# Transformer layer with position-corrected self-attention, cross-attention and feed-forward block

A Trainium2 kernel in raw Bass, and a series of changes to it. Each change is traced through the code, then its result is given.

The attention part runs G = 128 pairs, eight per head, and each pair g covers two blocks of 128 queries. In `body(g)` the tensor engine computes logits into `Sc`, transposes `probs` through a two-slot `ring`, sums the outputs and turns the previous pair's `halves` into `turns`. The scalar engine takes the exponentials, empties the ring slots, stores the projected `qk` and `V` of later heads and scales `turns` by `rsum` into `attn`. The vector engine builds the window corrections, maxima, row sums and reciprocals, gpsimd helps with the correction table, and the sync queue moves queries, keys and values. Counting semaphores such as `exp_done`, `slot_full`, `slot_out`, `scaled` and `rsum_done` order the engines, and each wait in a `body` names the total that the pair index implies.

## The inputs

The reference program's inputs, by name, type and shape:

~~~text
x: float32 [1, 2048, 256]
ctx_1024: float32 [1, 1601, 256]
L0_attn_Wq: float32 [256, 1024]
L0_attn_Wkv: float32 [256, 2048]
L0_attn_Wout: float32 [1024, 256]
L0_attn_b_out: float32 [256]
L0_attn_pos_emb: float32 [64, 64]
L0_xattn_Wq: float32 [256, 256]
L0_xattn_bq: float32 [256]
L0_xattn_Wk: float32 [256, 256]
L0_xattn_bk: float32 [256]
L0_xattn_Wv: float32 [256, 256]
L0_xattn_bv: float32 [256]
L0_xattn_Wo: float32 [256, 256]
L0_xattn_bo: float32 [256]
L0_ffn_U1: float32 [256, 64]
L0_ffn_V1: float32 [64, 1024]
L0_ffn_b1: float32 [1024]
L0_ffn_U2: float32 [1024, 64]
L0_ffn_V2: float32 [64, 256]
L0_ffn_b2: float32 [256]
~~~

## The kernel

This version passes the check below. Parts that the changes do not touch are left out, as marked.

~~~python
import concourse.bass as bass
from concourse import mybir
from contextlib import ExitStack
F32 = mybir.dt.float32
F32R = mybir.dt.float32r
I16 = mybir.dt.int16
I32 = mybir.dt.int32
ALU = mybir.AluOpType
ACT = mybir.ActivationFunctionType
AX = mybir.AxisListType
N, D = 2048, 256
H, C, T = 16, 64, 64
P = 128
NT = N // P
DC = D // P
BANK = 512
PAIRS = NT // 2
G = H * PAIRS
STEP = N // PAIRS
W = 176
BITS = 7
VW = C + 1
RND = 1.5 * 2.0 ** 23
TO_STEPS = 0.5 - 2.0 ** -23
TAIL = N - W
HALF = N // 2
QK = HALF + T
SATURATED = -(2.0 * (W - T + 1) - 1.0)
SLOTS0 = 8 + 2 * PAIRS - 4
SLOTS = 10
LATE_SLOTS = 8
WINDOW0, WINDOW1 = 3, 6
FIRST = 4
LASTP = G - PAIRS
LASTV = G - NT
M = 1601
MT = (M + P - 1) // P
MR = M - (MT - 1) * P
MB = [(b * BANK, min(BANK, M - b * BANK)) for b in range((M + BANK - 1) // BANK)]
EARLY = 5
def wait_apart(eng, sem, value, waited):
    eng.wait_ge(sem, value)
    eng.sem_inc(waited, 1)
def slots_before(g, late):
    if late:
        return SLOTS0 + SLOTS * LASTP + LATE_SLOTS * (g - LASTP)
    return SLOTS0 + SLOTS * g
# ... lines 48 to 71 left out
def attention(nc, A):
    x, Wq, Wkv, pos = A["x"], A["L0_attn_Wq"], A["L0_attn_Wkv"], A["L0_attn_pos_emb"]
    ident, attn, satmin, started, waited = A["ident"], A["attn"], A["satmin"], A["ident_ready"], A["waited"]
    with ExitStack() as ctx:
        def sb(name, shape, dt=F32):
            return ctx.enter_context(nc.sbuf_tensor(name, shape, dt))
        def pb(name, shape, dt=F32):
            return ctx.enter_context(nc.psum_tensor(name, shape, dt))
        def sem(name):
            return ctx.enter_context(nc.semaphore(name))
# ... lines 82 to 87 left out
        V = sb("V", [P, 4, NT, C])
# ... lines 89 to 163 left out
        UNIT = 3
        def queries(h, odd, block, unit=None):
            half = slice(0, C) if odd else slice(C, P)
            if unit is None:
                return qk[half, h % 2, int(odd), bass.ds(block // 2 * STEP, STEP)]
            return qk[half, h % 2, int(odd), bass.ds(block // 2 * STEP + unit * P, P)]
        SCANS = ["scan 0", "scan 1"]
        SC = len(SCANS)
        CHAIN = (["even"] + [f"mask {b}" for b in reversed(range(BITS))] + ["fractions"]
                 + [f"shift {b}" for b in reversed(range(1, BITS))]
                 + ["slopes", "last shift"])
        CH = len(CHAIN)
        @block.sync
        def _(sp):
# ... lines 178 to 181 left out
            for half in range(2):
                sp.dma_start(cut[half * C:(half + 1) * C, 0, 0:T], pos[:, :]).then_inc(pos_in, 16)
            def load_far(g, odd):
                h, t = g // PAIRS, g % PAIRS
                for i in range(2):
                    rows = slice(0, C) if i else slice(C, P)
                    sp.dma_start(q_far[rows, :], queries(h, odd, t, i)).then_inc(far_in, 16)
            def load_near(h):
                sp.dma_start(k_near[:, h % 2, 0:W], qk[C:P, h % 2, 1, HALF - W:HALF]).then_inc(k_near_in, 16)
            def load_now(g, odd):
                h, t = g // PAIRS, g % PAIRS
                sp.dma_start(q_now[0:C, :], queries(h, odd, t)).then_inc(now_in, 16)
                sp.dma_start(q_now[C:P, :], queries(h, odd, t)).then_inc(now_in, 16)
            def weights(h, values=True):
                for part in range(2):
# ... lines 197 to 204 left out
            def load_tile(g):
                sp.dma_start(xv[:, :, :], xT[:, :, bass.ds((g % NT) * P, P)]).then_inc(xv_in, 16)
# ... lines 207 to 218 left out
            def load_values(g):
                sp.dma_start(V_now[:, :, :], V[:, (g // PAIRS) % 4, :, :]).then_inc(v_in, 16)
            sp.wait_ge(slot_out, 8 + 2 * PAIRS)
            load_values(0)
            def body(g, odd, late=False, first=False, tile=True, far=True, head=False, near=False):
                base = slots_before(g, late)
                if far:
                    wait_apart(sp, near_full, g + 2, waited)
                    wait_apart(sp, slot_out, 8 + 2 * PAIRS if first else base - 4, waited)
                    load_far(g + 2, odd)
                if near:
                    wait_apart(sp, slot_out, base - 1, waited)
                    load_near(g // PAIRS + 1)
                if head:
                    wait_apart(sp, out_full, g, waited)
                    load_values(g)
                wait_apart(sp, bank_full, g * 4 + 4, waited)
                load_now(g + 1, not odd)
                if tile:
                    wait_apart(sp, slot_full, base + Slots().values + 1, waited)
                    load_tile(g + 1)
                if near:
                    wait_apart(sp, k_near_in, (g // PAIRS) * 16 + 32, waited)
            body(0, False, first=True)
            body(1, True, near=True)
            with sp.Fori(2, PAIRS, 2) as g:
                body(g, False)
                body(g + 1, True)
            weights(2)
            with sp.Fori(1, LASTV // PAIRS - 1) as h:
                body(h * PAIRS, False, head=True)
                body(h * PAIRS + 1, True, near=True)
                with sp.Fori(2, PAIRS, 2) as t:
                    body(h * PAIRS + t, False)
                    body(h * PAIRS + t + 1, True)
                weights(h + 2)
            body(LASTV - PAIRS, False, head=True)
            body(LASTV - PAIRS + 1, True, near=True)
            with sp.Fori(LASTV - PAIRS + 2, LASTV, 2) as g:
                body(g, False)
                body(g + 1, True)
            weights(H - 1, values=False)
            body(LASTV, False, tile=False, head=True)
            body(LASTV + 1, True, tile=False, near=True)
            with sp.Fori(LASTV + 2, LASTP, 2) as g:
                body(g, False, tile=False)
                body(g + 1, True, tile=False)
            sp.wait_ge(slot_full, slots_before(LASTP - 1, False) + Slots().values + 1)
            load_early(sp, A, A["ctx_in"])
            body(LASTP, False, late=True, tile=False, head=True)
            body(LASTP + 1, True, late=True, tile=False)
            with sp.Fori(LASTP + 2, G - 2, 2) as g:
                body(g, False, late=True, tile=False)
                body(g + 1, True, late=True, tile=False)
            body(G - 2, False, late=True, tile=False, far=False)
        @block.gpsimd
        def _(pool):
# ... lines 276 to 281 left out
            pool.wait_ge(consts, 4)
            for odd in range(2):
                of_q, of_k = (slice(0, C), slice(C, P)) if odd else (slice(C, P), slice(0, C))
                nc.gpsimd.memset(qk_scale[of_q, odd:odd + 1], C ** -0.5).then_inc(consts, 1)
                nc.gpsimd.memset(qk_scale[of_k, odd:odd + 1], 1.0).then_inc(consts, 1)
            def start_table(c):
                pool.wait_ge(near_out, c * 2 + 2)
                if not (isinstance(c, int) and c == 0):
                    wait_apart(pool, corr_done, c, waited)
                nc.gpsimd.tensor_copy(z[:, 0, :, :], near_table_in[:, :, :]).then_inc(z_in, 1)
# ... lines 292 to 297 left out
            products(0)
            with pool.Fori(1, G) as c:
                start_table(c)
                products(c)
        @block.scalar
        def _(act):
# ... lines 304 to 308 left out
            act.wait_ge(dve_consts, 5)
            def project(s, odd, base, k, alone=False):
                h, b = s // PAIRS, (s + 7) % PAIRS
                act.wait_ge(slot_full, base + k + 1)
                nc.scalar.activation(qk[:, h % 2, int(odd), bass.ds(b // 2 * STEP, STEP)], ring[k % 2][:, 0:STEP],
                                     ACT.Copy, scale=qk_scale[:, int(odd):int(odd) + 1])\
                    .then_inc(slot_out, 2 if alone else 1)
            def first_values(s, base):
# ... lines 317 to 320 left out
            def values(g, base, k):
                act.wait_ge(slot_full, base + k + 1)
                nc.scalar.activation(V[:, bass.ds((g // NT + 1) % 2 * 2, 2), g % NT, 0:C],
                                     ring[k % 2][:, 0:2 * C].rearrange("p (e c) -> p e c", c=C),
                                     ACT.Copy).then_inc(slot_out, 1)
            def near_tanh(c):
                act.wait_ge(near_full, c + 1)
                nc.scalar.activation(tanh[:, :, :],
                                     near_win, ACT.Tanh, scale=-0.5).then_inc(near_out, 1)
            def steps(c):
                act.wait_ge(near_out, c * 2 + 1)
                nc.scalar.activation(passed[:, :, :], tanh[:, :, :], ACT.Identity,
                                     bias=bias_one[:, :]).then_inc(step_in, 1)
            def positions(c):
                act.wait_ge(scanned, c * SC + SC)
                nc.scalar.activation(rnd[:, :, :], behind[:, :, :], ACT.Identity, scale=TO_STEPS,
                                     bias=bias_rnd[:, :]).then_inc(rounded, 1)
            def distances(c):
                act.wait_ge(rounded, c + 1)
                nc.scalar.activation(dist[:, :, :], rnd[:, :, :], ACT.Identity, scale=2.0,
                                     bias=bias_dist[:, :]).then_inc(dist_in, 1)
            def near_table(c, first=False):
                if not first:
                    wait_apart(act, z_in, c, waited)
                nc.scalar.activation(near_table_in[:, :, W - T:W], near_E, ACT.Copy).then_inc(near_out, 1)
            for s in range(PAIRS):
                project(s, s % 2 == 0, 8 + s * 2, 0)
                first_values(s, 8 + s * 2)
                if s == WINDOW0:
                    near_tanh(0)
                    near_table(0, first=True)
                    steps(0)
                    positions(0)
# ... lines 354 to 358 left out
            def transposed(u, base, slots, sets=range(4)):
                for s in sets:
                    k = slots[s]
                    act.wait_ge(slot_full, base + k + 1)
                    nc.scalar.activation(probsT[:, u, 4 * s:4 * s + 4, :],
                                         ring[k % 2][:, :].rearrange("p (t q) -> p t q", q=P),
                                         ACT.Copy).then_inc(slot_out, 1)
            def scale(g, u):
                h, t = g // PAIRS, g % PAIRS
                if u == 0:
                    act.wait_ge(rsum_done, g + 1)
                    wait_apart(act, turned, g + 1, waited)
                nc.scalar.activation(attn[:, t * 2 + u, bass.ds(h * C, C)], turns[:, u * C:(u + 1) * C], ACT.Copy,
                                     scale=rsum[:, u:u + 1]).then_inc(scaled, 1)
            def empty_halves(g):
                act.wait_ge(out_full, g + 1)
                nc.scalar.activation(halves[:, :, :], out[:, 0:2 * P].rearrange("p (u q) -> p u q", q=P),
                                     ACT.Copy).then_inc(halves_out, 1)
            def exp_half(g, u, half):
                if half == 0:
                    act.wait_ge(bias_ready, g * 2 + u + 1)
                cols = slice(half * 2 * BANK, (half + 1) * 2 * BANK)
                nc.scalar.activation(probs[:, u, cols], Sc[:, cols], ACT.Exp, bias=nbias[:, u:u + 1],
                                     accum_out=sums[:, u, half:half + 1]).then_inc(exp_done, 1)
            def body(g, odd, late=False, first=False, proj=True, val=True, far=True, near=True):
                base = slots_before(g, late)
                at = Slots()
                if near:
                    positions(g + 1)
                    distances(g + 1)
                if not first:
                    transposed(1, base, at.last)
                exp_half(g, 0, 0)
                exp_half(g, 0, 1)
                if not first:
                    empty_halves(g - 1)
                if far:
                    near_tanh(g + 2)
                    near_table(g + 2)
                    steps(g + 2)
                transposed(0, base, at.now)
                exp_half(g, 1, 0)
                if proj:
                    project(g + PAIRS, not odd, base, at.qk, alone=not val)
                if val:
                    values(g, base, at.values)
                exp_half(g, 1, 1)
                if not first:
                    scale(g - 1, 0)
                    scale(g - 1, 1)
            body(0, False, first=True)
            body(1, True)
            with act.Fori(2, LASTV, 2) as g:
                body(g, False)
                body(g + 1, True)
            with act.Fori(LASTV, LASTP, 2) as g:
                body(g, False, val=False)
                body(g + 1, True, val=False)
            with act.Fori(LASTP, G - 2, 2) as g:
                body(g, False, late=True, proj=False, val=False)
                body(g + 1, True, late=True, proj=False, val=False)
            body(G - 2, False, late=True, proj=False, val=False, far=False)
            body(G - 1, True, late=True, proj=False, val=False, far=False, near=False)
            base, at = slots_before(G, True), Slots()
            transposed(1, base, at.last)
            empty_halves(G - 1)
            scale(G - 1, 0)
            scale(G - 1, 1)
        @block.tensor
        def _(pe):
            pe.wait_ge(started, 2)
            for s in range(8):
                pe.wait_ge(x_in[s // 2], 16)
                if s >= 2:
                    pe.wait_ge(slot_out, s - 1)
                for j in range(4):
                    last = nc.tensor.transpose(ring[s % 2][:, j * P:(j + 1) * P],
                                               xs[:, s // 2 * 4 + j, s % 2 * P:(s % 2 + 1) * P],
                                               ident[:, :])
                last.then_inc(slot_full, 1)
            def project(s, odd, base, k, weights_at, alone=False):
                b = (s + 7) % PAIRS
                pe.wait_ge(w_in, weights_at)
                pe.wait_ge(slot_out, base + k - 1)
                at = 0 if odd else C
                for c in range(DC):
                    last = nc.tensor.matmul(ring[k % 2][:, 0:STEP], wqk[:, c, at:at + 2 * C],
                                            xT[:, c, bass.ds(b * STEP, STEP)],
                                            start=c == 0, stop=c == DC - 1)
                last.then_inc(slot_full, 2 if alone else 1)
            def project_values(s, base, k, ahead=False):
                if not ahead:
                    pe.wait_ge(xv_in, (s - PAIRS) * 16 + 16)
                pe.wait_ge(slot_out, base + k - 1)
                for i in range(2 if ahead else 1):
                    for c in range(DC):
                        tile = xT[:, c, (2 * s + i) * P:(2 * s + i + 1) * P] if ahead else xv[:, c, :]
                        last = nc.tensor.matmul(ring[k % 2][:, i * 2 * C:(i + 1) * 2 * C],
                                                tile, wv[:, c, :],
                                                start=c == 0, stop=c == DC - 1)
                last.then_inc(slot_full, 1)
            def window(c, par):
                pe.wait_ge(far_in, c * 32 + 32)
                for i in range(2):
                    rows = slice(0, C) if i else slice(C, P)
                    keys = k_near[:, par, :] if i else qk[C:P, par, 1, HALF - W:QK]
                    last = nc.tensor.matmul(rings[:, i, 0:W + T], q_far[rows, :], keys,
                                            start=True, stop=True)
# ... lines 467 to 469 left out
            for s in range(PAIRS):
# ... lines 471 to 479 left out
                if s == WINDOW1:
                    pe.wait_ge(slot_out, 8 + 2 * s + 2)
                    window(1, 0)
            def logits(par, u, half):
                cols = slice(half * BANK, (half + 1) * BANK)
                for r in range(2):
                    rows = slice(r * C, (r + 1) * C)
                    bank = half * 2 + r
                    last = nc.tensor.matmul(Sc[:, bank * BANK:(bank + 1) * BANK], q_now[rows, u * P:(u + 1) * P],
                                            qk[rows, par, r, cols], start=True, stop=True)
                last.then_inc(bank_full, 1)
            def transposes(u, base, slots, s):
                k = slots[s]
                pe.wait_ge(slot_out, base + k - 1)
                for j in range(4):
                    last = nc.tensor.transpose(ring[k % 2][:, j * P:(j + 1) * P],
                                               probs[:, u, (4 * s + j) * P:(4 * s + j + 1) * P], ident[:, :])
                last.then_inc(slot_full, 1)
            def outputs(g, base, slots, empty=True):
                if empty:
                    pe.wait_ge(halves_out, g)
                wait_apart(pe, v_in, g // PAIRS * 16 + 16, waited)
                for t in range(NT):
                    if t % 4 == 0:
                        pe.wait_ge(slot_out, base + slots[t // 4] + 1)
                    half = t % 2 * C
                    last = nc.tensor.matmul(out[half:half + C, 0:2 * P], V_now[:, token_tile(t), :],
                                            probsT[:, :, t, :], start=t < 2, stop=t >= NT - 2)
                last.then_inc(out_full, 1)
            def turns_of(g, evicted=True):
                pe.wait_ge(halves_out, g + 1)
                if evicted:
                    wait_apart(pe, scaled, g * 2, waited)
                for u in range(2):
                    last = nc.tensor.matmul(turns[:, u * C:(u + 1) * C], halves[:, u, :], fold[:, :],
                                            start=True, stop=True)
                last.then_inc(turned, 1)
            def body(g, odd, par, late=False, first=False, proj=True, val=True, far=True, far_par=None,
                     second=False):
                base = slots_before(g, late)
                at = Slots()
                pe.wait_ge(now_in, g * 32 + 32)
                if first:
                    pe.wait_ge(slot_out, 8 + 2 * PAIRS)
                if not first:
                    wait_apart(pe, exp_done, g * 4 - 1, waited)
                logits(par, 0, 0)
                if not first:
                    wait_apart(pe, exp_done, g * 4, waited)
                logits(par, 0, 1)
                if not first:
                    for n in range(4):
                        transposes(1, base, at.last, n)
                    outputs(g - 1, base, at.last, empty=not second)
                if far:
                    wait_apart(pe, slot_out, base + at.now[0], waited)
                    window(g + 2, par if far_par is None else far_par)
                wait_apart(pe, exp_done, g * 4 + 1, waited)
                logits(par, 1, 0)
                wait_apart(pe, exp_done, g * 4 + 2, waited)
                logits(par, 1, 1)
                if far:
                    wait_apart(pe, near_out, g * 2 + 6, waited)
                for n in range(4):
                    transposes(0, base, at.now, n)
                    if n == 1 and not first:
                        turns_of(g - 1, evicted=not second)
                if proj:
                    weights_at = (g // PAIRS) * 64 + 128 if val else H * 64 - 16
                    project(g + PAIRS, not odd, base, at.qk, weights_at, alone=not val)
                if val:
                    project_values(g + PAIRS, base, at.values)
            def head(at, par, start=0, **kw):
                with pe.Fori(start, PAIRS - 2, 2) as t:
                    body(at + t, False, par, **kw)
                    body(at + t + 1, True, par, **kw)
                if "late" in kw:
                    return
                body(at + PAIRS - 2, False, par, far_par=1 - par, **kw)
                body(at + PAIRS - 1, True, par, far_par=1 - par, **kw)
            body(0, False, 0, first=True)
            body(1, True, 0, second=True)
            head(0, 0, start=2)
            with pe.Fori(1, H - 3, 2) as h:
                head(h * PAIRS, 1)
                head(h * PAIRS + PAIRS, 0)
            head(LASTV - PAIRS, 1)
            head(LASTV, 0, val=False)
            head(LASTP, 1, late=True, proj=False, val=False)
            body(G - 2, False, 1, late=True, proj=False, val=False, far=False)
            body(G - 1, True, 1, late=True, proj=False, val=False, far=False)
            base, at = slots_before(G, True), Slots()
            pe.wait_ge(exp_done, 4 * G)
            for n in range(4):
                transposes(1, base, at.last, n)
            outputs(G - 1, base, at.last)
            turns_of(G - 1)
        @block.vector
        def _(dve):
            nc.vector.memset(zeros[:, :], 0.0).then_inc(dve_consts, 1)
            nc.vector.memset(bias_one[:, :], 1.0).then_inc(dve_consts, 1)
            nc.vector.memset(bias_rnd[:, :], RND).then_inc(dve_consts, 1)
            nc.vector.memset(bias_dist[:, :], -2.0 * RND).then_inc(dve_consts, 1)
            nc.vector.memset(z[:, :, :, :], 0.0).then_inc(dve_consts, 1)
            dve.wait_ge(dve_consts, 5)
            dve.wait_ge(pos_in, 32)
            nc.vector.tensor_scalar(table[:, :], posx[:, ::-1], cut[:, 0, T - 1:T], float(C) ** 0.5,
                                    ALU.subtract, ALU.mult).then_inc(tabled, 1)
            dve.wait_ge(tabled, 1)
            for par in range(2):
                nc.vector.tensor_copy(k_near[:, par, W:W + T], table[0:C, :])
                last = nc.vector.tensor_copy(qk[C:P, par, 1, HALF:QK], table[C:P, :])
            last.then_inc(tabled, 1)
            nc.vector.memset(satmin[:, :], 1e30).then_inc(ramped, 1)
            def after_scan(c, step):
                wait_apart(dve, scanned, c * SC + (SCANS.index(step) + 1), waited)
            def after(c, step):
                wait_apart(dve, shifted, c * CH + (CHAIN.index(step) + 1), waited)
            def scan_positions(c):
                dve.wait_ge(step_in, c + 1)
                for i in range(2):
                    nc.vector.tensor_tensor_scan(behind[:, i, ::-1], passed[:, i, ::-1], zeros[:, :], -1.0,
                                                 ALU.add, ALU.add).then_inc(scanned, 1)
            def saturation(c):
                after_scan(c, "scan 1")
                nc.vector.scalar_tensor_tensor(satmin[:, :], behind[:, :, 0], -1.0, satmin[:, :],
                                               ALU.mult, ALU.min).then_inc(ramped, 1)
            def masks(c):
                dve.wait_ge(dist_in, c + 1)
                nc.vector.tensor_scalar(even[:, :, :], dist[:, :, :], (4 << BITS) - 4, 1,
                                        ALU.bitwise_and, ALU.bitwise_or).then_inc(shifted, 1)
                for b in reversed(range(BITS)):
                    nc.vector.tensor_scalar(mask[:, b, :, :], dist[:, :, :], 2 << b, None,
                                            ALU.bitwise_and).then_inc(shifted, 1)
            def fractions(c):
                after(c, "even")
                nc.vector.tensor_tensor(frac[:, :, :], behind[:, :, :], even[:, :, :],
                                        ALU.subtract).then_inc(shifted, 1)
# ... lines 618 to 625 left out
            def slopes(c):
                after(c, "shift 1")
                nc.vector.tensor_tensor(z[:, 1, :, 1:W], z[:, 0, :, 1:W], z[:, 0, :, 0:W - 1],
                                        ALU.subtract).then_inc(shifted, 1)
            def last_shift(c):
                after(c, "slopes")
                nc.vector.copy_predicated(z[:, 1, :, 1:W - 1], mask[:, 0, :, 1:W - 1],
                                          z[:, 1, :, 2:W]).then_inc(shifted, 1)
# ... lines 634 to 641 left out
            def add_window(g, u):
                dve.wait_ge(bank_full, g * 4 + (u * 2 + 2))
                dve.wait_ge(corr_done, g + 1)
                nc.vector.tensor_tensor(Sc[:, TAIL + 1:N], Sc[:, TAIL + 1:N], corr[:, u, 1:W],
                                        ALU.add).then_inc(dve_unit, 1)
            def window_max(g, u):
                dve.wait_ge(dve_unit, g * 2 * UNIT + (u * UNIT + 2))
                half_max(g, u, 1)
            def bias(g, u):
                dve.wait_ge(dve_unit, g * 2 * UNIT + (u * UNIT + UNIT))
                nc.vector.tensor_reduce(nbias[:, u:u + 1], mx[:, u, 0:2], AX.X, ALU.max,
                                        negate=True).then_inc(bias_ready, 1)
            def invert(g, used=True):
                wait_apart(dve, summed, g * 2 + 2, waited)
                if used:
                    wait_apart(dve, scaled, g * 2, waited)
                nc.vector.reciprocal(rsum[:, :], rowsum[:, :]).then_inc(rsum_done, 1)
            def add_halves(g, u):
                dve.wait_ge(exp_done, g * 4 + u * 2 + 2)
                nc.vector.tensor_tensor(rowsum[:, u:u + 1], sums[:, u, 0:1], sums[:, u, 1:2],
                                        ALU.add).then_inc(summed, 1)
            def body(g, late=False, first=False, second=False, chain=True, scan=True):
                c = g + 1
                base = slots_before(g, late)
                half_max(g, 0, 0)
                if not first:
                    corrections(g)
                add_window(g, 0)
                window_max(g, 0)
                bias(g, 0)
                if not first:
                    add_halves(g - 1, 1)
                if chain:
                    masks(c)
                if not first:
                    invert(g - 1, used=not second)
                if chain:
                    fractions(c)
                    for b in reversed(range(2, BITS)):
                        shift(c, b)
                half_max(g, 1, 0)
                add_window(g, 1)
                window_max(g, 1)
                bias(g, 1)
                if scan:
                    scan_positions(c + 1)
                if chain:
                    shift(c, 1)
                if scan:
                    saturation(c + 1)
                if chain:
                    slopes(c)
                add_halves(g, 0)
                if chain:
                    last_shift(c)
            dve.wait_ge(ramped, 1)
            scan_positions(0)
            saturation(0)
            masks(0)
            fractions(0)
            for b in reversed(range(1, BITS)):
                shift(0, b)
            slopes(0)
            last_shift(0)
            corrections(0)
            scan_positions(1)
            saturation(1)
            body(0, first=True)
            body(1, second=True)
            with dve.Fori(2, LASTP) as g:
                body(g)
            with dve.Fori(LASTP, G - 2) as g:
                body(g, late=True)
            body(G - 2, late=True, scan=False)
            body(G - 1, late=True, chain=False, scan=False)
            add_halves(G - 1, 1)
            invert(G - 1)
def general_attention(nc, A):
    x, Wq, Wkv, pos = A["x"], A["L0_attn_Wq"], A["L0_attn_Wkv"], A["L0_attn_pos_emb"]
    ident, attn, satmin, waited = A["ident"], A["attn"], A["satmin"], A["waited"]
    with ExitStack() as ctx:
        def sb(name, shape, dt=F32):
            return ctx.enter_context(nc.sbuf_tensor("all_" + name, shape, dt))
        def pb(name, shape, dt=F32):
            return ctx.enter_context(nc.psum_tensor("all_" + name, shape, dt))
        def sem(name):
            return ctx.enter_context(nc.semaphore("all_" + name))
# ... lines 729 to 738 left out
        V = sb("V", [P, NT, VW])
# ... lines 740 to 776 left out
        out_full = sem("out_full")
        rsum_done = sem("rsum_done")
        out_read = sem("out_read")
        X_SLOTS = 8
        PROJ = 2 * (N // BANK) + PAIRS
        HEAD = PROJ + 4 * NT
        STEPS = 6
        PIECES = 2 * (T - 1)
# ... lines 785 to 789 left out
        def _(sp):
            with sp.If(needed(sp) > 0):
# ... lines 792 to 798 left out
                sp.wait_ge(slot_out, X_SLOTS)
                with sp.Fori(0, H) as h:
                    wait_apart(sp, slot_full, h * HEAD + X_SLOTS, waited)
                    for dst, src, lo in ((wq, Wq, 0), (wk, Wkv, 0), (wv, Wkv, H * C)):
# ... lines 803 to 808 left out
        def _(act):
            with act.If(needed(act) > 0):
                def empty(n, par, dst, src, **kw):
                    act.wait_ge(slot_full, n + 1)
                    nc.scalar.activation(dst, src, ACT.Copy, **kw).then_inc(slot_out, 1)
                act.wait_ge(consts, 2)
                for s in range(X_SLOTS):
                    half, c = s // 4, s % 4 // 2
                    at = half * N // 2 + s % 2 * BANK
                    empty(s, s % 2, xT[:, c, at:at + BANK], ring[s % 2][:, :])
                with act.Fori(0, H) as h:
                    base = h * HEAD + X_SLOTS
                    for b in range(N // BANK):
                        empty(base + b, b % 2, qT[:, b * BANK:(b + 1) * BANK], ring[b % 2][0:C, :],
                              scale=C ** -0.5)
                    for b in range(N // BANK):
                        empty(base + (4 + b), b % 2, kT[:, b * BANK:(b + 1) * BANK], ring[b % 2][0:C, :])
                    for s in range(PAIRS):
                        empty(base + (8 + s), s % 2, V[:, 2 * s:2 * s + 2, 0:C],
                              ring[s % 2][:, 0:2 * C].rearrange("p (t c) -> p t c", c=C))
                    with act.Fori(0, NT) as t:
                        u = h * NT + t
                        act.wait_ge(slot_out, h * HEAD + t * 4 + (X_SLOTS + PROJ))
                        nc.scalar.activation(q_now[:, :], qT[:, bass.ds(t * P, P)], ACT.Copy).then_inc(q_ready, 1)
                        act.wait_ge(logits_full, u + 1)
                        nc.scalar.activation(probs[:, :], Sc[:, :], ACT.Tanh, scale=0.5).then_inc(tanh_done, 1)
                        nc.scalar.activation(etab[:, :], tab[:, 0:T], ACT.Copy).then_inc(etab_done, 1)
                        act.wait_ge(bias_ready, u + 1)
# ... lines 837 to 903 left out
        def _(dve):
# ... lines 905 to 909 left out
            with dve.If(needed(dve) > 0):
# ... lines 911 to 918 left out
                with dve.Fori(0, H) as h:
                    with dve.Fori(0, NT) as t:
# ... lines 921 to 949 left out
                        wait_apart(dve, out_full, u + 1, waited)
                        nc.vector.reciprocal(rsum[:, :], out[:, C:VW]).then_inc(rsum_done, 1)
                        wait_apart(dve, rsum_done, u + 1, waited)
                        nc.vector.tensor_scalar(attn[:, t, bass.ds(h * C, C)], out[:, 0:C], rsum[:, 0:1],
                                                None, ALU.mult).then_inc(out_read, 1)
def cross_and_ffn(nc, A, out):
    with ExitStack() as ctx:
        def sb(name, shape, dt=F32):
            return ctx.enter_context(nc.sbuf_tensor(name, shape, dt))
        def pb(name, shape, dt=F32):
            return ctx.enter_context(nc.psum_tensor(name, shape, dt))
        def sem(name):
            return ctx.enter_context(nc.semaphore(name))
        ident, attn, started, waited = A["ident"], A["attn"], A["ident_ready"], A["waited"]
        KI = H * C // P
        R, FF = A["L0_ffn_U1"].shape[1], A["L0_ffn_V1"].shape[1]
        FC = FF // P
        EPS = 1e-5
# ... lines 968 to 995 left out
        QT = sb("QT", [P, DC, P])
# ... lines 997 to 1020 left out
        LOADS = 15
# ... lines 1022 to 1047 left out
        ORDER = [("cnT", "Z"), ("atT0", "X"), ("atT1", "X"), ("x2T", "Z"), ("prT0", "Y"), ("prT1", "Y"),
                 ("pT", "Z"), ("prT2", "Y"), ("prT3", "Y"), ("h0", "Z"), ("h1", "Z"), ("x1T", "X"),
                 ("qT", "Z"), ("QT", "X")]
        MISC = [("Wo", "Z"), ("Wout", "X"), ("V2", "Z")]
        NORM = [("x2", "Z"), ("x1", "X"), ("x3", "Z")]
        def numbered(order, stages):
            return {name: k for k, name in enumerate(n for n, s in order if s in stages)}
# ... lines 1055 to 1058 left out
        VSLOTS = [(0, 1), (1, 1)] + [(2 * k, 2) for k in range(1, MT // 2)] + [(MT - 1, 1)]
        CTX_SLOTS = 4 * len(MB) + len(VSLOTS)
# ... lines 1061 to 1127 left out
            def body(t, X=True, Z=True):
                s = numbered(NORM, ("X" if X else "") + ("Z" if Z else ""))
                base = at_iteration(NORM, t, 0)
                if Z:
                    inverse_deviation(base + s["x2"], 1)
                    pool.wait_ge(x2_done, t)
                    nc.gpsimd.tensor_tensor(x2b[:, :], x2[:, :], b2[:, :], ALU.add).then_inc(x2b_done, 1)
                if X:
                    input_residual(t + 1)
                    inverse_deviation(base + s["x1"], 0)
                    pool.wait_ge(x1_done, t + 2)
                    nc.gpsimd.tensor_tensor(x1b[:, (t + 1) % 2, :], x1[:, :], bo[:, :], ALU.add)\
                        .then_inc(x1b_done, 1)
                if Z:
                    inverse_deviation(base + s["x3"], 2)
# ... lines 1143 to 1153 left out
        def _(act):
            act.wait_ge(const2, 3)
            act.wait_ge(ctx_in, EARLY * 16)
            def empty(n, dst, src, func=ACT.Copy, par=None, **kw):
                act.wait_ge(slot_full, n + 1)
                nc.scalar.activation(dst, src(ring[par]), func, **kw).then_inc(slot_out, 1)
            n = 0
            for c in range(DC):
# ... lines 1162 to 1173 left out
            def body(t, stages):
                s = numbered(ORDER, stages)
                base = at_iteration(ORDER, t, CTX_SLOTS) if stages != "Z" else end_of(ORDER, CTX_SLOTS)
                def out_of(name, dst, src, func=ACT.Copy, **kw):
                    empty(base + s[name], dst, src, func, par=s[name] % 2, **kw)
                def chunks(r):
                    return r[:, 0:DC * P].rearrange("p (c q) -> p c q", q=P)
                def quad(r):
                    return r[:, :].rearrange("p (c q) -> p c q", q=P)
                if "Z" in stages:
                    out_of("cnT", cnT[:, :, :], chunks)
                if "X" in stages:
                    for j in range(2):
                        out_of(f"atT{j}", atT[:, 4 * j:4 * j + 4, :], quad)
                if "Y" in stages:
                    act.wait_ge(bias_ready, t + 1)
                    nc.scalar.activation(pr[:, :], Sc[:, 0:M], ACT.Exp, bias=nbias[:, 0:1]).then_inc(exp_done, 1)
                if "Z" in stages:
                    out_of("x2T", x2T[:, :, :], chunks)
                if "Y" in stages:
                    for j in range(2):
                        out_of(f"prT{j}", prT[:, 4 * j:4 * j + 4, :], quad)
                if "Z" in stages:
                    out_of("pT", pT[0:R, :], lambda r: r[0:R, 0:P])
                if "Y" in stages:
                    out_of("prT2", prT[:, 8:12, :], quad)
                    out_of("prT3", prT[0:MR, 12, :], lambda r: r[0:MR, 0:P])
                if "Z" in stages:
                    for j in range(2):
                        out_of(f"h{j}", hT[:, 4 * j:4 * j + 4, :], quad, ACT.Gelu_apprx_tanh)
                if "X" in stages:
                    out_of("x1T", x1T[:, :, :], chunks)
                if "Z" in stages:
                    out_of("qT", qT[:, :], lambda r: r[0:R, 0:P])
                if "X" in stages:
                    act.wait_ge(slot_full, base + s["QT"] + 1)
                    for c in range(DC):
                        last = nc.scalar.activation(QT[:, c, :], ring[s["QT"] % 2][:, c * P:(c + 1) * P],
                                                    ACT.Identity, bias=bq[:, c:c + 1])
                    last.then_inc(slot_out, 1)
# ... lines 1214 to 1221 left out
        def _(pe):
# ... lines 1223 to 1257 left out
            def body(t, stages):
# ... lines 1259 to 1276 left out
                def scores(b):
# ... lines 1278 to 1281 left out
                    last.then_inc(s_full, 1)
                def four_transposes(name, src, first, count=4, last_rows=P):
                    r = slot(name)
                    for j in range(count):
# ... lines 1286 to 1289 left out
                X, Y, Z = (q in stages for q in "XYZ")
# ... lines 1291 to 1391 left out
        def _(dve):
# ... lines 1393 to 1403 left out
            def body(t, stages):
                X, Y, Z = (q in stages for q in "XYZ")
                s = numbered(NORM, stages)
                last_z = stages == "Z"
                base = end_of(NORM, 0) if last_z else at_iteration(NORM, t, 0)
                if Z:
                    dve.wait_ge(x1b_done, t)
                    norm(base + s["x2"], base + s["x2"], 1, y2, x1b[:, (t + 1) % 2, :], x2, x2_done)
                if Y:
                    dve.wait_ge(s_full, t * 4 + 1)
                    bank_max(0)
                if Z:
                    scaled(base + s["x2"], 1, y2, x2, x2_done)
                if Y:
                    for b in range(1, 4):
                        dve.wait_ge(s_full, t * 4 + (b + 1))
                        bank_max(b)
                    dve.wait_ge(maxed, t * 4 + 4)
                    nc.vector.tensor_reduce(nbias[:, 0:1], mx[:, :], AX.X, ALU.max, negate=True)\
                        .then_inc(bias_ready, 1)
                if X:
                    dve.wait_ge(xb_done, t + 2)
                    norm(base + s["x1"], base + s["x1"], 0, y1, xb[:, :], x1, x1_done)
                    if not (isinstance(t, int) and t < 0):
                        dve.wait_ge(x1b_done, t + 1)
                    scaled(base + s["x1"], 0, y1, x1, x1_done)
                if Y:
                    dve.wait_ge(acc_full, t + 1)
                    nc.vector.reciprocal(rs[:, :], acc[:, D:D + 1]).then_inc(rs_done, 1)
                    dve.wait_ge(rs_done, t + 1)
                    nc.vector.scalar_tensor_tensor(cn[:, :], acc[:, 0:D], rs[:, 0:1], bv[:, :],
                                                   ALU.mult, ALU.add).then_inc(cn_done, 1)
                if Z:
                    dve.wait_ge(x2b_done, t)
                    norm(base + s["x3"], base + s["x3"], 2, y3, x2b[:, :], res, res_done)
                    if not (isinstance(t, int) and t == 1):
                        dve.wait_ge(stored, (t - 1) * 16)
                    scaled(base + s["x3"], 2, y3, res, res_done)
# ... lines 1442 to 1452 left out
def layer(nc, A, out):
    ctx = ExitStack()
    with ctx:
        def sb(name, shape, dt=F32):
            return ctx.enter_context(nc.sbuf_tensor(name, shape, dt))
        A["attn"] = sb("attn", [P, NT, H * C])
        A["xT"] = sb("xT", [P, DC, N])
        A["ctx_in"] = ctx.enter_context(nc.semaphore("ctx_in"))
        A["ident"] = ident = sb("ident", [P, P])
        A["satmin"] = sb("satmin", [P, 2])
        A["waited"] = ctx.enter_context(nc.semaphore("waited"))
        A["ident_ready"] = ident_ready = ctx.enter_context(nc.semaphore("ident_ready"))
# ... lines 1465 to 1474 left out
_INS = ["x", "ctx_1024", "L0_attn_Wq", "L0_attn_Wkv", "L0_attn_Wout", "L0_attn_b_out", "L0_attn_pos_emb",
        "L0_xattn_Wq", "L0_xattn_bq", "L0_xattn_Wk", "L0_xattn_bk", "L0_xattn_Wv", "L0_xattn_bv", "L0_xattn_Wo",
        "L0_xattn_bo", "L0_ffn_U1", "L0_ffn_V1", "L0_ffn_b1", "L0_ffn_U2", "L0_ffn_V2", "L0_ffn_b2"]
def kernel(**inputs):
# ... lines 1479 to 1484 left out
    for name in _INS:
        a = _np.ascontiguousarray(inputs[name])
        arrays[f"in_{name}_dram"] = a
        args[name] = nc.dram_tensor(f"in_{name}_dram", a.shape, _mybir.dt.from_np(a.dtype), kind="ExternalInput").ap()
    out = nc.dram_tensor("out_0_dram", (1, N, D), _mybir.dt.float32, kind="ExternalOutput").ap()
# ... lines 1490 to 1493 left out
~~~

## The check

Each version is built for the chip and then run in the instruction-level simulator with its race detector on. The run must end, and the outputs must be finite and agree with the reference within bounds. A version can fail by a data race (a PSUM bank conflict among them), a semaphore race, a deadlock, NaN or inf, wrong values, a read of memory that it has not written, or a refusal by the build. The simulator fills memory that was never written with NaN and refuses most reads of bytes that still belong to an earlier tile.

## Change 1, to the kernel above

This one passes the check and is taken as given; a later change starts from it.

~~~diff
--- before.py
+++ after.py
@@ -380,16 +380,22 @@
                 cols = slice(half * 2 * BANK, (half + 1) * 2 * BANK)
                 nc.scalar.activation(probs[:, u, cols], Sc[:, cols], ACT.Exp, bias=nbias[:, u:u + 1],
                                      accum_out=sums[:, u, half:half + 1]).then_inc(exp_done, 1)
-            def body(g, odd, late=False, first=False, proj=True, val=True, far=True, near=True):
+            def body(g, odd, late=False, first=False, second=False, proj=True, val=True, far=True, near=True):
                 base = slots_before(g, late)
                 at = Slots()
                 if near:
                     positions(g + 1)
+                if not first:
+                    transposed(1, base, at.last, range(2))
+                if near:
                     distances(g + 1)
                 if not first:
-                    transposed(1, base, at.last)
+                    transposed(1, base, at.last, range(2, 4))
                 exp_half(g, 0, 0)
                 exp_half(g, 0, 1)
+                if not first and not second:
+                    scale(g - 2, 0)
+                    scale(g - 2, 1)
                 if not first:
                     empty_halves(g - 1)
                 if far:
@@ -398,16 +404,13 @@
                     steps(g + 2)
                 transposed(0, base, at.now)
                 exp_half(g, 1, 0)
+                exp_half(g, 1, 1)
                 if proj:
                     project(g + PAIRS, not odd, base, at.qk, alone=not val)
                 if val:
                     values(g, base, at.values)
-                exp_half(g, 1, 1)
-                if not first:
-                    scale(g - 1, 0)
-                    scale(g - 1, 1)
             body(0, False, first=True)
-            body(1, True)
+            body(1, True, second=True)
             with act.Fori(2, LASTV, 2) as g:
                 body(g, False)
                 body(g + 1, True)
@@ -420,6 +423,8 @@
             body(G - 2, False, late=True, proj=False, val=False, far=False)
             body(G - 1, True, late=True, proj=False, val=False, far=False, near=False)
             base, at = slots_before(G, True), Slots()
+            scale(G - 2, 0)
+            scale(G - 2, 1)
             transposed(1, base, at.last)
             empty_halves(G - 1)
             scale(G - 1, 0)
@@ -515,7 +520,7 @@
                                             start=True, stop=True)
                 last.then_inc(turned, 1)
             def body(g, odd, par, late=False, first=False, proj=True, val=True, far=True, far_par=None,
-                     second=False):
+                     second=False, new_keys=False):
                 base = slots_before(g, late)
                 at = Slots()
                 pe.wait_ge(now_in, g * 32 + 32)
@@ -526,6 +531,8 @@
                 logits(par, 0, 0)
                 if not first:
                     wait_apart(pe, exp_done, g * 4, waited)
+                if new_keys:
+                    wait_apart(pe, slot_out, base - 1, waited)
                 logits(par, 0, 1)
                 if not first:
                     for n in range(4):
@@ -550,7 +557,10 @@
                 if val:
                     project_values(g + PAIRS, base, at.values)
             def head(at, par, start=0, **kw):
-                with pe.Fori(start, PAIRS - 2, 2) as t:
+                if start == 0:
+                    body(at, False, par, new_keys=True, **kw)
+                    body(at + 1, True, par, **kw)
+                with pe.Fori(2, PAIRS - 2, 2) as t:
                     body(at + t, False, par, **kw)
                     body(at + t + 1, True, par, **kw)
                 if "late" in kw:
@@ -673,8 +683,6 @@
                     add_halves(g - 1, 1)
                 if chain:
                     masks(c)
-                if not first:
-                    invert(g - 1, used=not second)
                 if chain:
                     fractions(c)
                     for b in reversed(range(2, BITS)):
@@ -683,6 +691,8 @@
                 add_window(g, 1)
                 window_max(g, 1)
                 bias(g, 1)
+                if not first:
+                    invert(g - 1, used=not second)
                 if scan:
                     scan_positions(c + 1)
                 if chain:
@@ -691,6 +701,8 @@
                     saturation(c + 1)
                 if chain:
                     slopes(c)
+                if not scan:
+                    dve.wait_ge(rsum_done, g)
                 add_halves(g, 0)
                 if chain:
                     last_shift(c)
~~~

## Change 2, on top of change 1

~~~diff
--- before.py
+++ after.py
@@ -385,12 +385,9 @@
                 at = Slots()
                 if near:
                     positions(g + 1)
-                if not first:
-                    transposed(1, base, at.last, range(2))
-                if near:
                     distances(g + 1)
                 if not first:
-                    transposed(1, base, at.last, range(2, 4))
+                    transposed(1, base, at.last)
                 exp_half(g, 0, 0)
                 exp_half(g, 0, 1)
                 if not first and not second:
@@ -570,10 +567,8 @@
             body(0, False, 0, first=True)
             body(1, True, 0, second=True)
             head(0, 0, start=2)
-            with pe.Fori(1, H - 3, 2) as h:
-                head(h * PAIRS, 1)
-                head(h * PAIRS + PAIRS, 0)
-            head(LASTV - PAIRS, 1)
+            for h in range(1, H - 2):
+                head(h * PAIRS, h % 2)
             head(LASTV, 0, val=False)
             head(LASTP, 1, late=True, proj=False, val=False)
             body(G - 2, False, 1, late=True, proj=False, val=False, far=False)
~~~

The change rejoins the two `transposed(1, ...)` calls after `distances` and replaces the tensor engine's loop over heads, with the `head` call after it, by an unrolled Python loop. Two things are to be checked: whether every head from 1 to `H - 3` runs once with the `par` of its `qk` and `k_near` buffers, and whether `distances` can wait on `rounded` before any ring slot is emptied without a cycle.

`range(1, H - 2)` gives h = 1 to 13. Each `head(h * PAIRS, h % 2)` emits two bodies, a loop with t = 2 and 4 that runs four, and two more with `far_par=1 - par`: eight bodies, g = 8h to 8h + 7. The calls cover g = 8 to 111, and `head(LASTV, 0, val=False)` continues at 112, which is head 14. `project` writes `qk[:, h % 2, ...]` and `load_near` writes `k_near[:, h % 2, ...]`, the index that `par` carries. In a head's last two bodies `window(g + 2, ...)` belongs to head h + 1, and `1 - par` is its index. Each head runs once on its own buffers.

`positions(g + 1)` stood ahead of every `transposed` already in the version it starts from; only `distances(g + 1)` moves ahead of the first two slots. Its one wait is `rounded` at g + 2. `positions(0)` to `positions(g + 1)` raise exactly g + 2, the last of them directly ahead in the same scalar queue. That wait needs no ring slot. The tensor engine merely parks on `slot_out` until `transposed(1, base, at.last)` empties the ring, so no circle closes.

Verdict: it passes the check.

Result: the version passed the check.

## Change 3, on top of change 2

~~~diff
--- before.py
+++ after.py
@@ -546,8 +546,8 @@
                     wait_apart(pe, near_out, g * 2 + 6, waited)
                 for n in range(4):
                     transposes(0, base, at.now, n)
-                    if n == 1 and not first:
-                        turns_of(g - 1, evicted=not second)
+                if not first:
+                    turns_of(g - 1, evicted=not second)
                 if proj:
                     weights_at = (g // PAIRS) * 64 + 128 if val else H * 64 - 16
                     project(g + PAIRS, not odd, base, at.qk, weights_at, alone=not val)
~~~

The change moves `turns_of(g - 1)` in the tensor body from after the second transpose group to after all four. Two things are to be checked: whether the scalar engine can empty all four groups and raise `halves_out` and `scaled` without first needing `turned` from this call, and whether `turns` is overwritten only after both `scale(g - 2)` calls have read it.

In scalar body g the order is `exp_half(g, 0, 1)`, `scale(g - 2, 0)`, `scale(g - 2, 1)`, `empty_halves(g - 1)`, then `transposed(0, base, at.now)`. The only `turned` wait there is in `scale(g - 2, 0)`, for g - 1, and `turns_of(g - 2)` in tensor body g - 1 raises it. `empty_halves(g - 1)` waits for `out_full` at g, raised by `outputs(g - 1)` ahead of the four transposes. All four groups can therefore be filled and emptied first. The moved call then waits for `halves_out` at g and `scaled` at 2(g - 1), both raised by instructions ahead of `transposed(0, ...)`. The `turned` count g that it raises is first needed by `scale(g - 1, 0)` in scalar body g + 1, or in the tail after body 127, so no circle closes.

`turns` is one buffer. `scale(0, ...)` to `scale(g - 2, ...)` raise `scaled` two each, 2(g - 1) in all, and `wait_apart(pe, scaled, g * 2, waited)`, called with g - 1, asks for exactly that. Both reads of pair g - 2 have completed before the new matmuls start. In body 1 `evicted` is False, and no earlier pair is held.

Verdict: it passes the check.

Result: the version passed the check.

## Change 4, to the kernel above

~~~diff
--- before.py
+++ after.py
@@ -420,6 +420,8 @@
             body(G - 2, False, late=True, proj=False, val=False, far=False)
             body(G - 1, True, late=True, proj=False, val=False, far=False, near=False)
             base, at = slots_before(G, True), Slots()
+            scale(G - 2, 0)
+            scale(G - 2, 1)
             transposed(1, base, at.last)
             empty_halves(G - 1)
             scale(G - 1, 0)
@@ -515,7 +517,7 @@
                                             start=True, stop=True)
                 last.then_inc(turned, 1)
             def body(g, odd, par, late=False, first=False, proj=True, val=True, far=True, far_par=None,
-                     second=False):
+                     second=False, new_keys=False):
                 base = slots_before(g, late)
                 at = Slots()
                 pe.wait_ge(now_in, g * 32 + 32)
~~~

The change adds `scale(G - 2, 0)` and `scale(G - 2, 1)` to the scalar engine's tail and an unused keyword `new_keys` to the tensor body. Two things are to be checked: whether `turns` holds pair `G - 2` until the tail's calls have read it, and whether the `scaled` wait in `invert(G - 1)` keeps `rsum` unchanged until every `scale(G - 2, ...)` has read it.

`turns_of(G - 1)` is the next writer of `turns`. It waits for `halves_out` at 128, which `empty_halves(G - 1)` raises, and that call stands behind the two added `scale` calls in the scalar engine's FIFO queue. `turns` keeps pair 126 until they have read it.

`body(G - 1)` already calls `scale(g - 1, 0)` and `scale(g - 1, 1)` with g - 1 = 126, which brings `scaled` to 127 × 2 = 254. `invert(G - 1)` waits for 254, so its reciprocal may overwrite `rsum` while the added calls still have to read it. That is one fault.

The added calls also write `attn[:, 12 + u, ...]` at columns 960 to 1023 a second time. The repeated `scale(126, 0)` waits for `rsum_done` and `turned` at 127, the totals that the first `scale(126, 0)` already had, so no wait covers that first write. This is met first: the reciprocal needs the body's `scale(126, 1)` to complete, and the repeat stands directly behind that instruction with its waits met. With `rsum` unchanged the repeat would store equal numbers, but the check counts two unordered writes to `attn` as a data race.

Verdict: it fails with a data race.

Result: the version failed with a data race.

~~~text
RaceCondition: Single-core race (core 0)
WRITE(attn) without proper synchronization with prior op WRITE(attn) which is Activation instruction #2808, but this WRITE is only synchronized with Activation instructions through #2803.
Prior Instruction I-2129 : ACT Activation out=[dt.float32@attn_set+13248:[[16384, 128], [1, 64]]] in=[dt.float32@turns_set:[[512, 128], [1, 64]], 0, dt.float32@rsum_set:[[2, 128], [1, 1]], 0] func=ActivationFunctionType.Copy  update:S[scaled]++1
Current Instruction I-2134 : ACT Activation out=[dt.float32@attn_set+13248:[[16384, 128], [1, 64]]] in=[dt.float32@turns_set:[[512, 128], [1, 64]], 0, dt.float32@rsum_set:[[2, 128], [1, 1]], 0] func=ActivationFunctionType.Copy  update:S[scaled]++1
~~~

## Change 5, to the kernel above

~~~diff
--- before.py
+++ after.py
@@ -542,8 +542,8 @@
                     wait_apart(pe, near_out, g * 2 + 6, waited)
                 for n in range(4):
                     transposes(0, base, at.now, n)
-                    if n == 1 and not first:
-                        turns_of(g - 1, evicted=not second)
+                if not first:
+                    turns_of(g - 1, evicted=not second)
                 if proj:
                     weights_at = (g // PAIRS) * 64 + 128 if val else H * 64 - 16
                     project(g + PAIRS, not odd, base, at.qk, weights_at, alone=not val)
~~~

The change moves `turns_of(g - 1)` in the tensor body from between the second and third transpose groups to after the fourth. Two things are to be checked: whether everything the scalar engine does before `scale(g - 1, 0)` waits on `turned` can finish without a cycle through the moved call, and whether `halves` and `turns` are each overwritten only after their readers for the earlier pair finish.

Before `scale(g - 1, 0)` waits for `turned` at g, scalar body g runs `empty_halves(g - 1)`, `transposed(0, base, at.now)`, `exp_half(g, 1, 0)`, `project`, `values` and `exp_half(g, 1, 1)`. The four transposes now precede the moved call and need only `slot_out` and earlier counts. `bias(g, 1)` needs `bank_full` from `logits(par, 1, 1)`, also earlier in the tensor queue. `project` and `project_values` stand behind `turns_of(g - 1)`, whose waits are `halves_out` at g, raised ahead of `transposed(0, ...)`, and `scaled` at 2(g - 1), raised at the end of scalar body g - 1. Neither depends on body g's `project` or on `turned` at g, so no circle forms.

`halves` is rewritten by `empty_halves(g)`, which waits for `out_full` at g + 1. `outputs(g)` raises it in tensor body g + 1, or in the tail for pair 127, behind `turns_of(g - 1)`, and the Trainium skill's TensorE: Matmul & The Clock Gate page says matmuls complete in program order. `turns` is rewritten by `turns_of(g)`, which waits for `scaled` at 2g, the total after both `scale(g - 1, ...)` calls. Each buffer is released by its readers.

Verdict: it passes the check.

Result: the version passed the check.
